# A change to a kernel

A Trainium2 kernel in Tile for eight cores. Each change is traced through the code before it is run; then its result is given, and at the end why.

## The inputs

From the reference program:

~~~python
kernel_name = 'mk_adj_resnorm_d1_adj_r2_240e25'
_drawn_inputs = setup_float32
def setup_float32(seed: int=0):
    np.random.seed(seed)
    _w = jnp.asarray
    def _rec_inputs():
        import jax
        import jax.numpy as jnp
        _gk = jax.random.key(0)
        x = -0.0002928 + 1 * jax.random.normal(jax.random.fold_in(_gk, 1), (3327, 512), jnp.float32)
        _w = (1.0 + jnp.arange(3327, dtype=jnp.float32)) ** (-0.5)
        _w = _w / _w.mean()
        _pij = jnp.clip(0.00120228 * _w[:, None] * _w[None, :], 0.0, 1.0)
        _a = jax.random.uniform(jax.random.fold_in(_gk, 2), (3327, 3327)) < _pij
        _af = _a.astype(jnp.float32)
        adj = _af
        return (x, adj)
    x, adj = _rec_inputs()
    def _L0_gnn_setup():
        import jax, jax.numpy as jnp
        import numpy as np
        import math
        SENT_DIM = 512
        N_SENT = 2048
        key = jax.random.key(0)
        ks = jax.random.split(key, 8)
        D = SENT_DIM
        s = 1.0 / math.sqrt(D)
        return {'sent_embed': jax.random.normal(ks[0], (N_SENT, D), dtype=jnp.float32), 'adj_tensor': jax.random.randint(ks[1], (N_SENT, N_SENT), 0, 2).astype(jnp.float32), 'W_q': jax.random.uniform(ks[2], (D, D), jnp.float32, -s, s), 'b_q': jax.random.uniform(ks[3], (D,), jnp.float32, -s, s), 'W_k': jax.random.uniform(ks[4], (D, D), jnp.float32, -s, s), 'b_k': jax.random.uniform(ks[5], (D,), jnp.float32, -s, s), 'W_v': jax.random.uniform(ks[6], (D, D), jnp.float32, -s, s), 'b_v': jax.random.uniform(ks[7], (D,), jnp.float32, -s, s)}
    _L0_gnn_all = _L0_gnn_setup()
    _L0_gnn_in = {k: v for k, v in _L0_gnn_all.items() if k in ('W_q', 'b_q', 'W_k', 'b_k', 'W_v', 'b_v')}
    del _L0_gnn_all
    return {'x': x, 'adj': adj, 'L0_gnn_W_q': _L0_gnn_in['W_q'], 'L0_gnn_b_q': _L0_gnn_in['b_q'], 'L0_gnn_W_k': _L0_gnn_in['W_k'], 'L0_gnn_b_k': _L0_gnn_in['b_k'], 'L0_gnn_W_v': _L0_gnn_in['W_v'], 'L0_gnn_b_v': _L0_gnn_in['b_v']}
def setup_float32(seed=0):
    import zlib
    import numpy as np
    out = dict(_drawn_inputs(seed))
    spreads = {}
    factors = {'L0_gnn_b_q': 28.826, 'L0_gnn_b_k': 64.0, 'L0_gnn_b_v': 3.276}
    for name, (base, spread) in spreads.items():
        noise = np.random.default_rng([zlib.crc32(name.encode()), seed]).standard_normal(out[name].shape)
        drawn = base * np.exp(spread * noise) if base else spread * noise
        out[name] = jnp.asarray(drawn.astype(out[name].dtype))
    for name, factor in factors.items():
        out[name] = (out[name] * factor).astype(out[name].dtype)
    return out
def setup_inputs():
    return {k: jnp.asarray(v).astype(jnp.bfloat16) for k, v in setup_float32(0).items()}
~~~

## The kernel

This version passes the check below.

~~~python
import math
from concourse import mybir
import concourse.bass as bass
from concourse.masks import make_identity
F = mybir.dt.float32
B = mybir.dt.bfloat16
A = mybir.AluOpType
AF = mybir.ActivationFunctionType
AX = mybir.AxisListType
N = 3327
D = 512
R = 416
NT = 26
SCALE = 1.0 / math.sqrt(D)
NEG = -10000.0
DEP = mybir.DependencyInfo(mybir.DependencyClass.Sync, mybir.DependencyReason.DATA)
LOW = -3.0e38
def input_shard_spec():
    return {}
def kernel(tc, ins, outs):
    nc = tc.nc
    x, adj, out = ins["x"], ins["adj"], outs[0]
    wq, bq = ins["L0_gnn_W_q"], ins["L0_gnn_b_q"]
    wk, bk = ins["L0_gnn_W_k"], ins["L0_gnn_b_k"]
    wv, bv = ins["L0_gnn_W_v"], ins["L0_gnn_b_v"]
    groups = [list(range(8))]
    PS = bass.MemoryType.PSUM
    with (
        tc.tile_pool(name="const", bufs=1) as cp,
        tc.tile_pool(name="work", bufs=2) as wp,
        tc.tile_pool(name="ps_s", bufs=2, space=PS) as ps_s,
        tc.tile_pool(name="ps_t", bufs=2, space=PS) as ps_t,
        tc.tile_pool(name="ps_a", bufs=1, space=PS) as ps_a,
        tc.tile_pool(name="ps_m", bufs=1, space=PS) as ps_m,
        tc.manual_schedule(engines={mybir.EngineType.PE}),
    ):
        ident = cp.tile([128, 128], B, name="ident")
        make_identity(nc, ident[:])
        warm = cp.tile([128, 512], B, name="warm")
        nc.vector.memset(warm[:], 0.0)
        identf = cp.tile([128, 128], F, name="identf")
        ef = cp.tile([128, 32], F, name="ef")
        eb = cp.tile([128, 32], B, name="eb")
        ef4 = cp.tile([128, 4, 32], F, name="ef4")
        ones_b = cp.tile([1, 128], B, name="ones_b")
        one_f = cp.tile([1, 1], F, name="one_f")
        halfneg = cp.tile([128, 1], F, name="halfneg")
        wqk = cp.tile([128, 8, D], B, name="wqk")
        wq_sb, wk_sb = wqk[:, 0:4, :], wqk[:, 4:8, :]
        wv_sb = cp.tile([128, 4, D], B, name="wv_sb")
        bq_sb = cp.tile([128, 4], B, name="bq_sb")
        bk_sb = cp.tile([128, 4], B, name="bk_sb")
        bv_sb = cp.tile([1, D], B, name="bv_sb")
        nc.scalar.dma_start(out=wq_sb, in_=wq.rearrange("(p c) d -> p c d", c=4))
        nc.scalar.dma_start(out=bq_sb[:], in_=bq.rearrange("(p c) -> p c", c=4))
        nc.scalar.dma_start(out=bk_sb[:], in_=bk.rearrange("(p c) -> p c", c=4))
        nc.scalar.dma_start(out=bv_sb[:], in_=bv.rearrange("(o d) -> o d", o=1))
        pid = nc.sync.partition_id()
        r0 = nc.sync.snap(pid * R)
        r3 = nc.s_assert_within(
            nc.sync.snap(r0 + 384 - pid // 7), 383, N - 32,
            skip_runtime_bounds_check_because="the core index is at most 7, and at 7 the row is 3295",
        )
        x_own = cp.tile([128, 3, D], B, name="x_own")
        x_own3 = cp.tile([32, D], B, name="x_own3")
        nc.sync.dma_start(
            out=x_own[:], in_=x[bass.ds(r0, 384), :].rearrange("(t p) d -> p t d", p=128)
        )
        nc.sync.dma_start(out=x_own3[:], in_=x[bass.ds(r3, 32), :])
        nc.sync.dma_start(out=wk_sb, in_=wk.rearrange("(p c) d -> p c d", c=4))
        adj_t = [cp.tile([128, 8 * R], B, name=f"adj{t}") for t in range(3)]
        adj3 = cp.tile([128, 2 * R], B, name="adj3")
        x_sb = cp.tile([128, NT, D], B, name="x_sb")
        x_rem = cp.tile([64, 4, D], B, name="x_rem")
        nc.sync.dma_start(out=adj_t[0][:, 0:N], in_=adj[bass.ds(r0, 128), :])
        pw = ps_m.tile([128, 512], F, name="misc")
        for k in range(10):
            nc.tensor.matmul(pw[:], lhsT=warm[:, 0:128], rhs=warm[:], start=True, stop=True)
        xoT = cp.tile([128, 4, R], B, name="xoT")
        for t in range(4):
            w = 128 if t < 3 else 32
            src = x_own[:, t, :] if t < 3 else x_own3[:]
            pt = ps_t.tile([128, 8, 128], B, name="pt")
            for c in range(4):
                nc.tensor.transpose(
                    pt[:, c, 0:w], src[:, c * 128 : (c + 1) * 128], ident[0:w, 0:w]
                )
            eng = nc.vector.tensor_copy if t % 2 == 0 else nc.scalar.copy
            eng(out=xoT[:, :, t * 128 : t * 128 + w], in_=pt[:, 0:4, 0:w])
        xA = cp.tile([128, 4, 8, 256], B, name="xA")
        xB = cp.tile([128, 4, 8, 160], B, name="xB")
        with tc.collective(replica_groups=groups, shared_outs=[xA[:], xB[:]], sems=2) as cc:
            i0 = cc.remote_dma_broadcast_einops(
                xA[:], xoT[:, :, 0:256], remote_sem=cc.sems[0], repeat="R p c i -> S p c R i"
            )
            i1 = cc.remote_dma_broadcast_einops(
                xB[:], xoT[:, :, 256:416], remote_sem=cc.sems[1], repeat="R p c i -> S p c R i"
            )
            cc.wait_inc(cc.sems[0], i0, acquire=[xA[:]])
            cc.wait_inc(cc.sems[1], i1, acquire=[xB[:]])
        xo3r = cp.tile([128, 4, 128], B, name="xo3r")
        for g in range(4):
            nc.gpsimd.tensor_copy(out=xo3r[:, :, 32 * g : 32 * g + 32], in_=xoT[:, :, 384:416])
        nc.vector.tensor_copy(out=identf[:], in_=ident[:])
        nc.vector.tensor_reduce(
            out=ef[:], in_=identf[:].rearrange("p (g i) -> p i g", g=4), axis=AX.X, op=A.add
        )
        nc.vector.tensor_copy(out=eb[:], in_=ef[:])
        nc.gpsimd.tensor_copy(out=ef4[:], in_=ef[:, None, :].to_broadcast([128, 4, 32]))
        nc.vector.memset(ones_b[:], 1.0)
        nc.vector.memset(one_f[:], 1.0)
        nc.vector.memset(halfneg[:], -0.5)
        m1 = cp.tile([128, 4, D], B, name="m1")
        for h in range(2):
            pm = ps_s.tile([128, 2, 512], F, name="s")
            for k in range(2):
                m = 2 * h + k
                for c in range(4):
                    nc.tensor.matmul(
                        pm[:, k, :],
                        lhsT=wq_sb[:, c, m * 128 : (m + 1) * 128],
                        rhs=wk_sb[:, c, :],
                        start=(c == 0),
                        stop=(c == 3),
                    )
            if h == 0:
                gate = nc.vector.tensor_copy(out=m1[:, 0:2, :], in_=pm[:])
            else:
                nc.vector.tensor_copy(out=m1[:, 2, :], in_=pm[:, 0, :])
                nc.scalar.copy(out=m1[:, 3, :], in_=pm[:, 1, :])
        def wt_b(pv, wt, bt):
            for m in range(4):
                for c in range(4):
                    nc.tensor.matmul(
                        pv[:, m : m + 1],
                        lhsT=wt[:, c, m * 128 : (m + 1) * 128],
                        rhs=bt[:, c : c + 1],
                        start=(c == 0),
                        stop=(c == 3),
                    )
        w_sb = cp.tile([128, 4], F, name="w_sb")
        pv = ps_m.tile([128, 512], F, name="misc")
        wt_b(pv, wk_sb, bq_sb)
        nc.vector.tensor_scalar_mul(out=w_sb[:], in0=pv[:, 0:4], scalar1=SCALE)
        qT = cp.tile([128, 4, R], B, name="qT")
        for h in range(2):
            pq = ps_s.tile([128, 2, 512], F, name="s")
            for c in range(4):
                for k in range(2):
                    m = 2 * h + k
                    nc.tensor.matmul(
                        pq[:, k, 0:R],
                        lhsT=m1[:, c, m * 128 : (m + 1) * 128],
                        rhs=xoT[:, c, :],
                        start=(c == 0),
                        stop=(c == 3),
                    )
            nc.scalar.activation(
                out=qT[:, 2 * h, :], in_=pq[:, 0, 0:R], func=AF.Identity,
                bias=w_sb[:, 2 * h : 2 * h + 1], scale=SCALE,
            )
            nc.vector.tensor_scalar(
                out=qT[:, 2 * h + 1, :], in0=pq[:, 1, 0:R], scalar1=SCALE,
                scalar2=w_sb[:, 2 * h + 1 : 2 * h + 2], op0=A.mult, op1=A.add,
            )
        u_sb = cp.tile([128, 4], B, name="u_sb")
        pu = ps_m.tile([128, 512], F, name="misc")
        wt_b(pu, wq_sb, bk_sb)
        nc.vector.tensor_copy(out=u_sb[:], in_=pu[:, 0:4])
        c_sb = cp.tile([128, 4], F, name="c_sb")
        pc = ps_m.tile([128, 512], F, name="misc")
        for t in range(4):
            for c in range(4):
                lhs = xoT[:, c, t * 128 : (t + 1) * 128] if t < 3 else xo3r[:, c, :]
                nc.tensor.matmul(
                    pc[:, t : t + 1], lhsT=lhs, rhs=u_sb[:, c : c + 1], start=(c == 0), stop=False
                )
            for c in range(4):
                nc.tensor.matmul(
                    pc[:, t : t + 1],
                    lhsT=bq_sb[:, c : c + 1].to_broadcast([128, 128]),
                    rhs=bk_sb[:, c : c + 1],
                    start=False,
                    stop=(c == 3),
                )
        nc.vector.tensor_scalar_mul(out=c_sb[:], in0=pc[:, 0:4], scalar1=SCALE)
        def late(**kw):
            d = nc.sync.dma_start(**kw)
            tc.add_manual_dep(d.ins, gate.ins.name, DEP, reason="the all-gather goes first")
        xr = x[0:2912, :].rearrange("(r i) d -> i r d", i=R)
        xA_sb = x_sb[:, 0:16, :].rearrange("p (r t) d -> p t r d", t=2)
        for t in range(2):
            late(out=xA_sb[:, t, 0:4, :], in_=xr[128 * t : 128 * t + 128, 0:4])
        late(out=adj_t[1][:, 0:N], in_=adj[bass.ds(r0 + 128, 128), :])
        for t in range(2):
            late(out=xA_sb[:, t, 4:7, :], in_=xr[128 * t : 128 * t + 128, 4:7])
        late(out=x_sb[:, 14:16, :], in_=x[2912:3168, :].rearrange("(t p) d -> p t d", p=128))
        late(out=x_sb[:, 16:23, :], in_=xr[256:384])
        late(out=x_sb[:, 23, :], in_=x[3168:3296, :])
        for r in range(8):
            n = 32 if r < 7 else 31
            rows = x[R * r + 384 : R * r + 384 + n, :]
            late(out=x_sb[32 * (r % 4) : 32 * (r % 4) + n, 24 + r // 4, :], in_=rows)
        late(out=adj_t[2][:, 0:N], in_=adj[bass.ds(r0 + 256, 128), :])
        late(out=wv_sb[:], in_=wv.rearrange("(c p) d -> p c d", p=128))
        for r in range(8):
            n = 32 if r < 7 else 31
            rows = x[R * r + 384 : R * r + 384 + n, :]
            late(out=x_rem[32 * (r % 2) : 32 * (r % 2) + n, r // 2, :], in_=rows)
        nc.vector.memset(adj3[96:128, 2 * R - 1 : 2 * R], 0.0)
        for g in range(4):
            n = 2 * R if g < 3 else 2 * R - 1
            late(
                out=adj3[32 * g : 32 * g + 32, 0:n],
                in_=adj[bass.ds(r3, 32), 2 * R * g : 2 * R * g + n],
            )
        xBr = cp.tile([128, 4, 8, 32], B, name="xBr")
        nc.scalar.copy(out=xBr[:, :, 0:7, :], in_=xB[:, :, 0:7, 128:160])
        nc.scalar.copy(out=xBr[:, :, 7, 0:31], in_=xB[:, :, 7, 129:160])
        nc.gpsimd.memset(xBr[:, :, 7, 31:32], 0.0)
        wvT = cp.tile([128, 4, D], B, name="wvT")
        def build_wvT():
            for e in range(4):
                pt = ps_t.tile([128, 8, 128], B, name="pt")
                for c in range(4):
                    nc.tensor.transpose(
                        pt[:, c, :], wv_sb[:, e, c * 128 : (c + 1) * 128], ident[:]
                    )
                nc.scalar.copy(out=wvT[:, :, e * 128 : (e + 1) * 128], in_=pt[:, 0:4, :])
        CH = [(0, 1024), (1024, 2048), (2048, 3072), (3072, N)]
        def columns(c, k, b):
            if k < 2:
                r = 4 * k + 2 * b
                return xA[:, c, r : r + 2, :].rearrange("p r i -> p (r i)"), 512
            if k == 2:
                return xB[:, c, 4 * b : 4 * b + 4, 0:128], 512
            return xBr[:, c, :, :].rearrange("p r i -> p (r i)")[:, 0:255], 255
        def adj_view(a, k):
            v = a[:].rearrange("p (r i) -> p r i", i=R)
            if k < 2:
                return v[:, 4 * k : 4 * k + 4, 0:256], 256
            if k == 2:
                return v[:, :, 256:384], 128
            return None, 32
        def masked_max(m, e, dst, n, acc):
            nc.vector.tensor_scalar(
                out=e[:, 0:n], in0=m[:, 0:n], scalar1=0.0, scalar2=NEG, op0=A.is_equal, op1=A.mult
            )
            nc.vector.tensor_tensor_reduce(
                out=dst, in0=m[:, 0:n], in1=e[:, 0:n], scale=1.0, scalar=LOW,
                op0=A.add, op1=A.max, accum_out=acc,
            )
        def S_chunk(t, k, tt, mx):
            lo, hi = CH[k]
            n = hi - lo
            sp = ps_s.tile([128, 2, 512], F, name="s")
            spf = sp[:].rearrange("p a b -> p (a b)")
            nb = 2 if k < 3 else 1
            for c in range(4):
                for b in range(nb):
                    rhs, w = columns(c, k, b)
                    nc.tensor.matmul(
                        sp[:, b, 0:w], lhsT=qT[:, c, t * 128 : (t + 1) * 128], rhs=rhs,
                        start=(c == 0), stop=(c == 3),
                    )
            m_sb = wp.tile([128, 1024], F, name="m_sb")
            e_sb = wp.tile([128, 1024], F, name="e_sb", bufs=1)
            a = adj_t[t][:].rearrange("p (r i) -> p r i", i=R)
            def p1(o, i0, i1):
                nc.vector.scalar_tensor_tensor(
                    out=o, in0=i0, scalar=c_sb[:, t : t + 1], in1=i1, op0=A.add, op1=A.mult
                )
            if k < 3:
                i1, w = adj_view(adj_t[t], k)
                p1(
                    m_sb[:, 0:n].rearrange("p (r i) -> p r i", i=w),
                    spf[:, 0:n].rearrange("p (r i) -> p r i", i=w), i1,
                )
            else:
                p1(
                    m_sb[:, 0:224].rearrange("p (r i) -> p r i", i=32),
                    spf[:, 0:224].rearrange("p (r i) -> p r i", i=32), a[:, 0:7, 384:416],
                )
                p1(m_sb[:, 224:255], spf[:, 224:255], a[:, 7, 384:415])
            masked_max(m_sb, e_sb, tt[:, lo:hi], n, mx[:, k : k + 1])
        def softmax_begin():
            return wp.tile([128, N], F, name="tt"), wp.tile([128, 4], F, name="mx")
        def exp_chunks(tt, P, ls, nm, ks):
            for k in ks:
                lo, hi = CH[k]
                nc.scalar.activation(
                    out=P[:, lo:hi], in_=tt[:, lo:hi], func=AF.Exp, bias=nm[:], scale=1.0,
                    accum_out=ls[:, k : k + 1],
                )
        def neg_max(mx):
            nm = wp.tile([128, 1], F, name="nm")
            nc.vector.tensor_reduce(out=nm[:], in_=mx, axis=AX.X, op=A.max, negate=True)
            return nm
        def softmax_end(tt, mx):
            nm = neg_max(mx[:])
            P = wp.tile([128, N], B, name="P")
            ls = wp.tile([128, 4], F, name="ls")
            exp_chunks(tt, P, ls, nm, range(4))
            l = wp.tile([128, 1], F, name="l")
            nc.vector.tensor_reduce(out=l[:], in_=ls[:], axis=AX.X, op=A.add)
            rl = wp.tile([128, 1], F, name="rl")
            nc.vector.reciprocal(out=rl[:], in_=l[:])
            return P, rl
        def T_chunk(P, pT, b):
            cnt = min(8, NT - b)
            pt = ps_t.tile([128, 8, 128], B, name="pt")
            for k in range(cnt):
                lo = (b + k) * 128
                hi = min(lo + 128, N)
                nc.tensor.transpose(pt[0 : hi - lo, k, :], P[:, lo:hi], ident[:])
            if cnt == 8:
                eng = nc.vector.tensor_copy if b == 0 else nc.scalar.copy
                eng(out=pT[:, b : b + 8, :], in_=pt[:])
            else:
                nc.scalar.copy(out=pT[:, b, :], in_=pt[:, 0, :])
                nc.scalar.copy(out=pT[0:127, b + 1, :], in_=pt[0:127, 1, :])
        def AX_chunk(ax, pT, b, first=0, last=NT - 1):
            for j in range(b, min(b + 8, NT)):
                k = 128 if j < NT - 1 else 127
                nc.tensor.matmul(
                    ax[:], lhsT=pT[0:k, j, :], rhs=x_sb[0:k, j, :], start=(j == first), stop=(j == last)
                )
        def finish(cc, t, y_ps, x_res, w):
            h = wp.tile([128, D], F, name="h", bufs=1)
            nc.vector.scalar_tensor_tensor(
                out=h[0:w], in0=y_ps[0:w], scalar=0.0, in1=x_res, op0=A.max, op1=A.add
            )
            st = wp.tile([128, 6], F, name="st")
            nc.vector.bn_stats(out=st[0:w], in_=h[0:w])
            mv = wp.tile([128, 2], F, name="mv")
            nc.vector.bn_aggr(out=mv[0:w], in_=st[0:w])
            rs = wp.tile([128, 1], F, name="rs")
            nc.vector.tensor_scalar_add(out=rs[0:w], in0=mv[0:w, 1:2], scalar1=1e-5)
            nc.gpsimd.tensor_tensor(out=rs[0:w], in0=rs[0:w], in1=halfneg[0:w], op=A.pow)
            o = wp.tile([w, D], B, name=f"o{w}", bufs=2 if w == 128 else 1)
            nc.vector.tensor_scalar(
                out=o[:], in0=h[0:w], scalar1=mv[0:w, 0:1], scalar2=rs[0:w], op0=A.subtract, op1=A.mult
            )
            rc, sem = rcs[t], cc.sems[t % 2]
            inc = cc.remote_dma_broadcast_einops(rc, o[:], remote_sem=sem, repeat="R p f -> S p R f")
            cc.wait_inc(sem, inc, acquire=[rc])
            lo = 128 * t
            nc.sync.dma_start(
                out=out[0:2912, :].rearrange("(r i) d -> i r d", i=R)[lo : lo + w], in_=rc[:, 0:7, :]
            )
            if t < 3:
                nc.sync.dma_start(out=out[2912 + lo : 2912 + lo + w, :], in_=rc[:, 7, :])
            else:
                nc.sync.dma_start(out=out[N - 31 : N, :], in_=rc[1:32, 7, :])
        def project_T(axn, w):
            aT = wp.tile([128, 4, 128], B, name="aT")
            if w == 128:
                pab = ps_t.tile([128, 8, 128], B, name="pt")
                for c in range(4):
                    nc.tensor.transpose(pab[:, c, :], axn[:, c * 128 : (c + 1) * 128], ident[:])
                nc.scalar.copy(out=aT[:], in_=pab[:, 0:4, :])
            else:
                pa = ps_m.tile([128, 512], F, name="misc")
                for c in range(4):
                    nc.tensor.matmul(
                        pa[:, c * 32 : (c + 1) * 32], lhsT=axn[:, c * 128 : (c + 1) * 128], rhs=eb[:],
                        start=True, stop=True,
                    )
                nc.vector.tensor_copy(
                    out=aT[:, :, 0:w], in_=pa[:, 0:128].rearrange("p (c i) -> p c i", c=4)
                )
            return aT
        def project_y(cc, t, aT):
            w = 128 if t < 3 else 32
            y = ps_m.tile([128, 512], F, name="misc")
            nc.tensor.matmul(y[0:w], lhsT=ones_b[:, 0:w], rhs=bv_sb[:], start=True, stop=False)
            for c in range(4):
                nc.tensor.matmul(y[0:w], lhsT=aT[:, c, 0:w], rhs=wvT[:, c, :], start=False, stop=(c == 3))
            finish(cc, t, y, x_own[:, t, :] if t < 3 else x_own3[:], w)
        def AX_end(ax, rl):
            axn = wp.tile([128, D], B, name="axn")
            nc.scalar.activation(out=axn[:], in_=ax[:], func=AF.Copy, scale=rl[:])
            return axn
        def S_small():
            sp = ps_s.tile([128, 2, 512], F, name="s")
            for c in range(4):
                for b in range(3):
                    for g in range(4):
                        if b == 0:
                            rhs = xA[:, c, 2 * g : 2 * g + 2, :].rearrange("p r i -> p (r i)")
                            dst = sp[32 * g : 32 * g + 32, 0, :]
                        elif b == 1:
                            rhs = xB[:, c, 2 * g : 2 * g + 2, 0:128]
                            dst = sp[32 * g : 32 * g + 32, 1, 0:256]
                        else:
                            rhs = xBr[:, c, 2 * g : 2 * g + 2, :].rearrange("p r i -> p (r i)")
                            dst = sp[32 * g : 32 * g + 32, 1, 256:320]
                        nc.tensor.matmul(
                            dst, lhsT=qT[:, c, 384:416], rhs=rhs, start=(c == 0 and b < 2),
                            stop=(c == 3), tile_position=(0, 32 * g), skip_group_check=(b > 0),
                        )
            spf = sp[:].rearrange("p a b -> p (a b)")
            tt = wp.tile([128, N], F, name="tt")
            mx = wp.tile([128, 4], F, name="mx")
            m_sb = wp.tile([128, 1024], F, name="m_sb")
            e_sb = wp.tile([128, 1024], F, name="e_sb", bufs=1)
            a3 = adj3[:].rearrange("p (r i) -> p r i", i=R)
            n = 2 * R
            for lo, w, i0 in ((0, 256, 0), (512, 128, 256), (768, 32, 384)):
                nc.vector.scalar_tensor_tensor(
                    out=m_sb[:, lo : lo + 2 * w].rearrange("p (r i) -> p r i", i=w),
                    in0=spf[:, lo : lo + 2 * w].rearrange("p (r i) -> p r i", i=w),
                    scalar=c_sb[:, 3:4], in1=a3[:, :, i0 : i0 + w], op0=A.add, op1=A.mult,
                )
            nc.vector.memset(m_sb[96:128, n - 1 : n], LOW)
            masked_max(m_sb, e_sb, tt[:, 0:n], n, mx[:, 0:1])
            return tt, mx
        def S_small_end(tt, mx):
            n = 2 * R
            pmx = ps_m.tile([128, 512], F, name="misc")
            nc.tensor.transpose(pmx[0:1, 0:128], mx[:, 0:1], identf[:])
            m32 = wp.tile([1, 32], F, name="m32")
            nc.vector.tensor_reduce(
                out=m32[:], in_=pmx[0:1, 0:128].rearrange("p (g i) -> p i g", g=4), axis=AX.X, op=A.max,
                negate=True,
            )
            m128 = wp.tile([1, 4, 32], F, name="m128")
            nc.vector.tensor_copy(out=m128[:], in_=m32[:, None, :].to_broadcast([1, 4, 32]))
            pm2 = ps_m.tile([128, 512], F, name="misc")
            nc.tensor.matmul(
                pm2[:, 0:1], lhsT=m128[:].rearrange("p a b -> p (a b)"), rhs=one_f[:], start=True, stop=True
            )
            nm = wp.tile([128, 1], F, name="nm")
            nc.vector.tensor_copy(out=nm[:], in_=pm2[:, 0:1])
            P = wp.tile([128, N], B, name="P")
            ls = wp.tile([128, 4], F, name="ls")
            nc.scalar.activation(
                out=P[:, 0:n], in_=tt[:, 0:n], func=AF.Exp, bias=nm[:], scale=1.0, accum_out=ls[:, 0:1]
            )
            pl = ps_m.tile([128, 512], F, name="misc")
            nc.tensor.matmul(
                pl[:, 0:1], lhsT=ef4[:].rearrange("p a b -> p (a b)"), rhs=ls[:, 0:1], start=True, stop=True
            )
            rl = wp.tile([128, 1], F, name="rl")
            nc.vector.reciprocal(out=rl[:], in_=pl[:, 0:1])
            return P, rl
        def T_small(P):
            pt = ps_t.tile([128, 8, 128], B, name="pt")
            for k in range(6):
                nc.tensor.transpose(pt[:, k, :], P[:, k * 128 : (k + 1) * 128], ident[:])
            nc.tensor.transpose(pt[0:64, 6, :], P[:, 768:832], ident[:])
            pT = wp.tile([128, NT, 128], B, name="pT")
            nc.vector.tensor_copy(out=pT[:, 0:6, :], in_=pt[:, 0:6, :])
            nc.vector.tensor_copy(out=pT[0:64, 6, :], in_=pt[0:64, 6, :])
            return pT
        def AX_small(ax, pT, ks):
            for k in ks:
                for g in range(4):
                    if k < 4:
                        kk, rhs = 128, x_sb[:, 2 * (2 * g + k // 2) + k % 2, :]
                    elif k < 6:
                        kk, rhs = 128, x_sb[:, 16 + 2 * g + k - 4, :]
                    else:
                        kk = 64 if g < 3 else 63
                        rhs = x_rem[0:kk, g, :]
                    nc.tensor.matmul(
                        ax[32 * g : 32 * g + 32, :], lhsT=pT[0:kk, k, 32 * g : 32 * g + 32], rhs=rhs,
                        start=(k == 0), stop=(k == 6), tile_position=(0, 32 * g),
                    )
        def new_pT():
            return wp.tile([128, NT, 128], B, name="pT")
        def new_ax():
            return ps_a.tile([128, 512], F, name="ax")
        rc1 = cp.tile([128, 8, D], B, name="rc1")
        rc2 = cp.tile([128, 8, D], B, name="rc2")
        rcs = [wqk[:], rc1[:], rc2[:], wqk[0:32]]
        tt, mx = softmax_begin()
        P = wp.tile([128, N], B, name="P")
        ls = wp.tile([128, 4], F, name="ls")
        S_chunk(0, 0, tt, mx)
        S_chunk(0, 1, tt, mx)
        nm0 = neg_max(mx[:, 0:2])
        exp_chunks(tt, P, ls, nm0, (0, 1))
        S_chunk(0, 2, tt, mx)
        S_chunk(0, 3, tt, mx)
        nm = neg_max(mx[:])
        exp_chunks(tt, P, ls, nm, (2, 3))
        corr = wp.tile([128, 1], F, name="corr")
        nc.scalar.activation(out=corr[:], in_=nm0[:], func=AF.Exp, bias=nm[:], scale=-1.0)
        pT, ax = new_pT(), new_ax()
        nxt = softmax_begin()
        S_chunk(1, 0, *nxt)
        T_chunk(P, pT, 0)
        T_chunk(P, pT, 8)
        S_chunk(1, 1, *nxt)
        AX_chunk(ax, pT, 0, 0, 15)
        S_chunk(1, 2, *nxt)
        AX_chunk(ax, pT, 8, 0, 15)
        ax_a = wp.tile([128, D], F, name="h", bufs=1)
        nc.scalar.copy(out=ax_a[:], in_=ax[:])
        S_chunk(1, 3, *nxt)
        P1, rl1 = softmax_end(*nxt)
        nxt = softmax_begin()
        S_chunk(2, 0, *nxt)
        ax = new_ax()
        T_chunk(P, pT, 16)
        T_chunk(P, pT, 24)
        S_chunk(2, 1, *nxt)
        AX_chunk(ax, pT, 16, 16)
        AX_chunk(ax, pT, 24, 16)
        l = wp.tile([128, 1], F, name="l")
        l2 = wp.tile([128, 2], F, name="l2")
        nc.vector.tensor_reduce(
            out=l2[:], in_=ls[:].rearrange("p (a b) -> p a b", b=2), axis=AX.X, op=A.add
        )
        nc.vector.scalar_tensor_tensor(
            out=l[:], in0=l2[:, 0:1], scalar=corr[:], in1=l2[:, 1:2], op0=A.mult, op1=A.add
        )
        rl = wp.tile([128, 1], F, name="rl")
        nc.vector.reciprocal(out=rl[:], in_=l[:])
        nc.vector.scalar_tensor_tensor(
            out=ax_a[:], in0=ax_a[:], scalar=corr[:], in1=ax[:], op0=A.mult, op1=A.add
        )
        axn = wp.tile([128, D], B, name="axn")
        nc.scalar.activation(out=axn[:], in_=ax_a[:], func=AF.Copy, scale=rl[:])
        P, rl = P1, rl1
        with tc.collective(replica_groups=groups, shared_outs=[wqk[:], rc1[:]], sems=2) as cc:
            pT, ax = new_pT(), new_ax()
            T_chunk(P, pT, 0)
            T_chunk(P, pT, 8)
            S_chunk(2, 2, *nxt)
            build_wvT()
            AX_chunk(ax, pT, 0)
            aT = project_T(axn, 128)
            S_chunk(2, 3, *nxt)
            P2, rl2 = softmax_end(*nxt)
            T_chunk(P, pT, 16)
            AX_chunk(ax, pT, 8)
            project_y(cc, 0, aT)
            nxt = S_small()
            T_chunk(P, pT, 24)
            AX_chunk(ax, pT, 16)
            AX_chunk(ax, pT, 24)
            axn = AX_end(ax, rl)
            P, rl = P2, rl2
            pT, ax = new_pT(), new_ax()
            T_chunk(P, pT, 0)
            T_chunk(P, pT, 8)
            aT = project_T(axn, 128)
            AX_chunk(ax, pT, 0)
            project_y(cc, 1, aT)
        with tc.collective(replica_groups=groups, shared_outs=[rc2[:], wqk[0:32]], sems=2) as cc:
            T_chunk(P, pT, 16)
            AX_chunk(ax, pT, 8)
            P3, rl3 = S_small_end(*nxt)
            T_chunk(P, pT, 24)
            AX_chunk(ax, pT, 16)
            AX_chunk(ax, pT, 24)
            axn = AX_end(ax, rl)
            pT3, ax3 = T_small(P3), new_ax()
            aT = project_T(axn, 128)
            AX_small(ax3, pT3, range(0, 3))
            project_y(cc, 2, aT)
            AX_small(ax3, pT3, range(3, 7))
            axn = AX_end(ax3, rl3)
            project_y(cc, 3, project_T(axn, 32))
~~~

## The check

Each version is built for the chip and then run in the instruction-level simulator with its race detector on. The run must end, and the outputs must be finite and agree with the reference within bounds. A version can fail by a data race, a semaphore race, a deadlock, NaN or inf, wrong values, a read of memory that it has not written, or a refusal by the build. The simulator fills memory that was never written with NaN and refuses most reads of bytes that still belong to an earlier tile. Tile gives a tile its slot at its first write; tiles of one tag take their slots in the order in which the code first writes them, while other ready work may be reordered; a deadlock over slots is found when the kernel is built.

## Change 1, to the kernel above

~~~diff
--- before.py
+++ after.py
@@ -32,7 +32,7 @@
         tc.tile_pool(name="ps_t", bufs=2, space=PS) as ps_t,
         tc.tile_pool(name="ps_a", bufs=1, space=PS) as ps_a,
         tc.tile_pool(name="ps_m", bufs=1, space=PS) as ps_m,
-        tc.manual_schedule(engines={mybir.EngineType.PE}),
+        tc.manual_schedule(engines={mybir.EngineType.PE, mybir.EngineType.Pool}),
     ):
         ident = cp.tile([128, 128], B, name="ident")
         make_identity(nc, ident[:])
@@ -264,7 +264,7 @@
                         start=(c == 0), stop=(c == 3),
                     )
             m_sb = wp.tile([128, 1024], F, name="m_sb")
-            e_sb = wp.tile([128, 1024], F, name="e_sb", bufs=1)
+            e_sb = wp.tile([128, 1024], F, name="e_sb")
             a = adj_t[t][:].rearrange("p (r i) -> p r i", i=R)
             def p1(o, i0, i1):
                 nc.vector.scalar_tensor_tensor(
@@ -341,7 +341,7 @@
             nc.vector.tensor_scalar(
                 out=o[:], in0=h[0:w], scalar1=mv[0:w, 0:1], scalar2=rs[0:w], op0=A.subtract, op1=A.mult
             )
-            rc, sem = rcs[t], cc.sems[t % 2]
+            rc, sem = rcs[t], cc.sems[max(t - 1, 0)]
             inc = cc.remote_dma_broadcast_einops(rc, o[:], remote_sem=sem, repeat="R p f -> S p R f")
             cc.wait_inc(sem, inc, acquire=[rc])
             lo = 128 * t
@@ -403,7 +403,7 @@
             tt = wp.tile([128, N], F, name="tt")
             mx = wp.tile([128, 4], F, name="mx")
             m_sb = wp.tile([128, 1024], F, name="m_sb")
-            e_sb = wp.tile([128, 1024], F, name="e_sb", bufs=1)
+            e_sb = wp.tile([128, 1024], F, name="e_sb")
             a3 = adj3[:].rearrange("p (r i) -> p r i", i=R)
             n = 2 * R
             for lo, w, i0 in ((0, 256, 0), (512, 128, 256), (768, 32, 384)):
@@ -471,9 +471,10 @@
             return wp.tile([128, NT, 128], B, name="pT")
         def new_ax():
             return ps_a.tile([128, 512], F, name="ax")
-        rc1 = cp.tile([128, 8, D], B, name="rc1")
-        rc2 = cp.tile([128, 8, D], B, name="rc2")
-        rcs = [wqk[:], rc1[:], rc2[:], wqk[0:32]]
+        rcs = [wqk[:]]
+        for ap in (xA[:, 0:2], xA[:, 2:4], xB[0:32].rearrange("p c r i -> p (c r i)")[:, 0 : 8 * D]):
+            flat = ap if len(ap.shape) == 2 else ap.rearrange("p c r i -> p (c r i)")
+            rcs.append(flat.rearrange("p (r f) -> p r f", f=D))
         tt, mx = softmax_begin()
         P = wp.tile([128, N], B, name="P")
         ls = wp.tile([128, 4], F, name="ls")
@@ -524,7 +525,7 @@
         axn = wp.tile([128, D], B, name="axn")
         nc.scalar.activation(out=axn[:], in_=ax_a[:], func=AF.Copy, scale=rl[:])
         P, rl = P1, rl1
-        with tc.collective(replica_groups=groups, shared_outs=[wqk[:], rc1[:]], sems=2) as cc:
+        with tc.collective(replica_groups=groups, shared_outs=rcs[0:1], sems=1) as cc:
             pT, ax = new_pT(), new_ax()
             T_chunk(P, pT, 0)
             T_chunk(P, pT, 8)
@@ -538,6 +539,7 @@
             AX_chunk(ax, pT, 8)
             project_y(cc, 0, aT)
             nxt = S_small()
+        with tc.collective(replica_groups=groups, shared_outs=rcs[1:], sems=3) as cc:
             T_chunk(P, pT, 24)
             AX_chunk(ax, pT, 16)
             AX_chunk(ax, pT, 24)
@@ -549,7 +551,6 @@
             aT = project_T(axn, 128)
             AX_chunk(ax, pT, 0)
             project_y(cc, 1, aT)
-        with tc.collective(replica_groups=groups, shared_outs=[rc2[:], wqk[0:32]], sems=2) as cc:
             T_chunk(P, pT, 16)
             AX_chunk(ax, pT, 8)
             P3, rl3 = S_small_end(*nxt)
~~~

### Trace

1. The hunks, in order.
 - `manual_schedule` gains `EngineType.Pool`: GpSimd instructions now keep code order as PE's do.
 - `e_sb` in `S_chunk` loses `bufs=1`, so its tag takes the pool default of 2.
 - In `finish`, the semaphore index becomes `max(t - 1, 0)`.
 - `e_sb` in `S_small` loses `bufs=1`.
 - Tiles `rc1` and `rc2` go. `rcs` becomes `wqk[:]`, two halves of `xA` and a 32-partition view of `xB`.
 - The first output collective shares `rcs[0:1]` with `sems=1`.
 - A second collective opens straight after `S_small`, sharing `rcs[1:]` with `sems=3`.
 - The old second collective header goes.

2. Space. The two `e_sb` sites carry the same tag and both now use 2 slots, so they do not disagree. The growth is 1024 × 4 = 4096 bytes per partition. `rc1` and `rc2` each held 8 × 512 × 2 = 8192 bytes, so 16384 are freed. The total falls by 12288 bytes. PSUM pools are untouched.

3. Shapes of the new receive views.
 - `xA` is [128, 4, 8, 256]. `xA[:, 0:2]` holds 2 × 8 × 256 = 4096 elements per partition; c steps 2048, r steps 256, so `(c r i)` merges into one contiguous run, and `(r f)` with f=512 gives [128, 8, 512]. `xA[:, 2:4]` starts at element 4096 and does not overlap the first half.
 - `xB[0:32]` has 4 × 8 × 160 = 5120 elements per partition; the slice `0 : 8 * D` keeps 4096, giving [32, 8, 512]. That AP is already 2-D, so `len(ap.shape) == 2` passes it unchanged to the final split.
 - `o` is [128, 512] for t=0..2 and [32, 512] for t=3. With `repeat="R p f -> S p R f"` and eight ranks, each destination matches.
 - The reads `rc[:, 0:7, :]`, `rc[:, 7, :]` and `rc[1:32, 7, :]` stay inside these shapes. All are bf16. Partitions come only from dim 0, as the Trainium skill's SBUF page requires of operands.

4. Semaphore indices by hand. t=0 gives 0 in the first collective, which has 1. t=1 gives 0, t=2 gives 1 and t=3 gives 2 in the second, which has 3. Does any in-flight pair share a semaphore? Within the second collective each of the three broadcasts has its own, and `cc` passed to `project_y(cc, 1, aT)` onward is the rebound one. The t=0 call precedes the second `with`, so it uses the first object. The caution on the Trainium skill's DMA page, that two transfers in flight on one semaphore can satisfy a wait early, is met. Total requested across the two output collectives stays 4.

5. Can a peer overwrite `xA` or `xB` while this core still needs them? The last readers must be found.
 - `columns` reads `xA` for k<2 and `xB` for k=2, only from `S_chunk`; the last such call is `S_chunk(2, 3, *nxt)`, whose k=3 reads `xBr`, preceded by `S_chunk(2, 2, *nxt)`.
 - `S_small` reads `xA[:, c, 2 * g : 2 * g + 2, :]` and `xB[:, c, 2 * g : 2 * g + 2, 0:128]`.
 - `xBr` is filled by two `nc.scalar.copy` calls out of `xB`, far earlier in the code.
 After the second `with` opens come `T_chunk`, `T_small`, `AX_chunk`, `AX_end`, `AX_small`, `project_*`, `S_small_end`, `new_pT` and `new_ax`; none names `xA` or `xB`, which `finish` touches only as `rc`. `AX_small` reads `x_sb` and `x_rem`.
 So every read of the gathered input is traced before `shared_outs=rcs[1:]`, and these reads are the accesses the entry handshake must wait for.

6. Does the handshake cover earlier local readers? Its body is not printed. The old kernel's second collective shared `wqk[0:32]`, whose earlier readers included the t=0 output DMA, and its first shared `wqk[:]`, read by the m1 and `wt_b` matmuls. Peers could write safely there only if the ready signal follows traced readers of a shared region. Here the regions are sub-APs of `xA` and `xB`, the same kind of object. The placement after `nxt = S_small()` is what makes those readers known; an entry before it would have been unsafe. The `xA` writes of the input all-gather are complete by `cc.wait_inc(cc.sems[0], i0, acquire=[xA[:]])`, which the readers follow.

7. Can the two halves of `xA` race with each other? The output DMA for t=1 reads elements 0..4095 while the t=2 broadcast may land in 4096..8191. The bytes are disjoint. `wqk` is now received into once only, so the former write of its first 32 partitions over the t=0 result disappears.

8. Does Pool in code order deadlock? The visible Pool list is: `make_identity`; the four `xo3r` copies; `ef4`; the `xBr` memset; then `pow` for t=0, 1, 2, 3. Broadcasts and waits may lie on Pool too; the engine is not printed, so assume the worst, that all do.
 - Input gather: broadcasts need `xoT`, made from PE transposes and DVE or ScalarE copies, none needing later Pool work. The wait then holds Pool until all peers have sent. `xo3r` comes after it, so PE's `pc` matmuls wait for the gather; no peer's send depends on `pc`, so this costs only time.
 - `ef4` needs `ef` from DVE, which needs `ident` from Pool's first instructions. Order is consistent.
 - t=0: `pow` needs `rs` from DVE after the y matmul; broadcast and wait follow. Peers reach their own t=0 send without needing this core's later Pool work.
 - Second entry: it needs PE to finish `S_small`, which comes after the y matmul of t=0 in PE order. Does PE need Pool between? `S_small` gets a `ps_s` slot freed by the DVE masks, not by Pool. No cycle.
 - t=1..3: in each, PE feeds DVE, DVE feeds `pow`, `pow` feeds the final `tensor_scalar` into `o`, then the send. PE's next `misc` tile needs only DVE's first read of `y_ps`.
 Both manual orders are code order, and DVE takes only ready work, so code order itself is a valid sequence.

9. Slots under that order. No Pool instruction first writes a rotating `wp` tile; `pow` rewrites `rs`, already begun by `tensor_scalar_add`. The third `o128` takes the slot of t=0's `o`, whose send and wait precede it on Pool. `e_sb` with two slots only loosens DVE. The tags `h`, `tt` and `P` are first written in the same code order as before.

10. Consecutive Pool instructions through SBUF: the Trainium skill's GPSIMD page warns that the cores are not ordered against each other. `pow` reads and writes the same partitions of `rs`, each core its own; the `xo3r` copies write disjoint columns. No neighbour reads another core's partitions apart from what Tile orders itself.

11. Weighing. Shapes, semaphore counts, space and both manual orders close. The riskiest access is a peer's broadcast into `xA` or `xB` against this core's `S_small` matmuls; it is closed by opening `with tc.collective(replica_groups=groups, shared_outs=rcs[1:], sems=3)` after `nxt = S_small()`. What remains is the unprinted interplay of the collective with a manually ordered Pool. The forecast is a pass.

Verdict before the run: it passes the check (chance of passing: 80 in 100).

### Result

The version passed the check.

## Why change 1 passed

A near version failed with a data race:

~~~text
concourse.bass_interp.WorkerRaceCondition: Worker process crashed during simulation: 3 (exit code 1), 4 (exit code 1), 5 (exit code 1), 6 (exit code 1), 7 (exit code 1), 8 (exit code 1)
Worker 3 raised bass_rust.RaceCondition: Multi-core race on xA_187: prior op issued by core 2, current op issued by core 4 (detected on core 2)
WRITE(xA_187) without proper synchronization with prior op READ(xA_187) which is core 2 PE instruction #672, but this WRITE is only synchronized with core 2 PE instructions through #464.
[cut]
~~~

From that version to this one:

~~~diff
--- before.py
+++ after.py
@@ -265,5 +265,5 @@
                     )
             m_sb = wp.tile([128, 1024], F, name="m_sb")
-            e_sb = wp.tile([128, 1024], F, name="e_sb", bufs=1)
+            e_sb = wp.tile([128, 1024], F, name="e_sb")
             a = adj_t[t][:].rearrange("p (r i) -> p r i", i=R)
             def p1(o, i0, i1):
@@ -342,5 +342,5 @@
                 out=o[:], in0=h[0:w], scalar1=mv[0:w, 0:1], scalar2=rs[0:w], op0=A.subtract, op1=A.mult
             )
-            rc, sem = rcs[t], cc.sems[t]
+            rc, sem = rcs[t], cc.sems[max(t - 1, 0)]
             inc = cc.remote_dma_broadcast_einops(rc, o[:], remote_sem=sem, repeat="R p f -> S p R f")
             cc.wait_inc(sem, inc, acquire=[rc])
@@ -404,5 +404,5 @@
             mx = wp.tile([128, 4], F, name="mx")
             m_sb = wp.tile([128, 1024], F, name="m_sb")
-            e_sb = wp.tile([128, 1024], F, name="e_sb", bufs=1)
+            e_sb = wp.tile([128, 1024], F, name="e_sb")
             a3 = adj3[:].rearrange("p (r i) -> p r i", i=R)
             n = 2 * R
@@ -472,8 +472,8 @@
         def new_ax():
             return ps_a.tile([128, 512], F, name="ax")
-        rc1 = cp.tile([128, 8, D], B, name="rc1")
-        rc2 = cp.tile([128, 8, D], B, name="rc2")
-        rc3 = xA[0:32, 0:2].rearrange("p c r i -> p (c r i)").rearrange("p (r f) -> p r f", f=D)
-        rcs = [wqk[:], rc1[:], rc2[:], rc3]
+        rcs = [wqk[:]]
+        for ap in (xA[:, 0:2], xA[:, 2:4], xB[0:32].rearrange("p c r i -> p (c r i)")[:, 0 : 8 * D]):
+            flat = ap if len(ap.shape) == 2 else ap.rearrange("p c r i -> p (c r i)")
+            rcs.append(flat.rearrange("p (r f) -> p r f", f=D))
         tt, mx = softmax_begin()
         P = wp.tile([128, N], B, name="P")
@@ -526,5 +526,5 @@
         nc.scalar.activation(out=axn[:], in_=ax_a[:], func=AF.Copy, scale=rl[:])
         P, rl = P1, rl1
-        with tc.collective(replica_groups=groups, shared_outs=rcs, sems=4) as cc:
+        with tc.collective(replica_groups=groups, shared_outs=rcs[0:1], sems=1) as cc:
             pT, ax = new_pT(), new_ax()
             T_chunk(P, pT, 0)
@@ -540,4 +540,5 @@
             project_y(cc, 0, aT)
             nxt = S_small()
+        with tc.collective(replica_groups=groups, shared_outs=rcs[1:], sems=3) as cc:
             T_chunk(P, pT, 24)
             AX_chunk(ax, pT, 16)
~~~

The change reuses `xA` and `xB` as receive buffers, so it could most easily have broken where a peer's push lands while this core's PE still reads them as the moving operand of the score matmuls. The last such reads are in `S_small`, for example `rhs = xA[:, c, 2 * g : 2 * g + 2, :]`. The line that keeps it right is `with tc.collective(replica_groups=groups, shared_outs=rcs[1:], sems=3) as cc:`, which stands after `nxt = S_small()`. The rule, from the code and the message together, is that a collective's entry orders a peer's write only behind the reads that it covers.

The near version put `rc3`, a view of `xA[0:32, 0:2]`, into `shared_outs=rcs` of a collective opened before `S_chunk(2, 2, *nxt)`, `S_chunk(2, 3, *nxt)` and `S_small()`. Its message names a WRITE of `xA` by core 4 against a READ by core 2, PE instruction #672, while the write was synchronized with PE only through #464. The read is likely a score matmul of `S_small`, the only PE reader of `xA` inside that collective; the message does not name its line. Only `rcs[3]` lay in `xA` there, so the write is likely the t=3 broadcast. Moving the entry past `S_small` puts those reads before the handshake.

On a chip. No chip run of this version is shown, and a pass in the simulator leaves that open.

The trace in hindsight. The forecast was right. Step 5 decided it: it listed the last readers of `xA` and `xB` and placed them before the second entry.
Step 8 is false in "The wait then holds Pool until all peers have sent": here `cc.wait_inc` without `block_collective=True` executes nothing and by itself holds no engine; later accesses to the `acquire=` buffers wait. Step 9's "whose send and wait precede it on Pool" is loose for the same reason: that `cc.wait_inc` itself executes nothing on Pool. Step 8's consequence, "so PE's `pc` matmuls wait for the gather", falls with it: `xo3r` and the `pc` matmuls touch neither `xA` nor `xB`. The conclusion of no deadlock stands.
Step 6 rested on the unprinted entry code, which it said; the pass and the near version's message settle that doubt for these buffers. The element offsets 0 and 4096 in `xA`, the 5120 elements per partition of `xB`, the 12288 bytes saved and the semaphore indices 0, 0, 1, 2 recount correctly.

To carry over. When a buffer that PE still reads is reused as a remote receive target, find its last local reader and check that the collective sharing it is entered after that reader.
